# A change to a kernel

A Trainium2 kernel in raw Bass. Each change is traced through the code before it is run; then its result is given, and at the end why.

## The inputs

From the reference program:

~~~python
kernel_name = 'mk_xattn_seq_d1_seqx_r2_432b35'
~~~

The reference program's inputs, by name, type and shape:

~~~text
x: float32 [16, 256, 512]
ctx_1024: float32 [16, 256, 512]
fside_BxSx2_0: float32 [16, 256, 2]
fside_BxS2x2_0: float32 [16, 256, 2]
mask_BxS2_bf1: bool [16, 256]
L0_xattn_q_norm_g: float32 [512]
L0_xattn_q_norm_b: float32 [512]
L0_xattn_kv_norm_g: float32 [512]
L0_xattn_kv_norm_b: float32 [512]
L0_xattn_in_proj_w: float32 [1536, 512]
L0_xattn_in_proj_b: float32 [1536]
L0_xattn_out_proj_w: float32 [512, 512]
L0_xattn_out_proj_b: float32 [512]
L0_xattn_spatial_scale: float32 [16]
L0_xattn_spatial_offset: float32 [16]
L0_xattn_mlp_norm_g: float32 [512]
L0_xattn_mlp_norm_b: float32 [512]
L0_xattn_mlp_w1: float32 [2048, 512]
L0_xattn_mlp_b1: float32 [2048]
L0_xattn_mlp_w2: float32 [512, 2048]
L0_xattn_mlp_b2: float32 [512]
~~~

## The kernel

This version passes the check below. Parts that the changes do not touch are left out, as marked.

~~~python
import itertools
from contextlib import ExitStack
import concourse.bass as bass
from concourse import mybir
F32 = mybir.dt.float32
F16 = mybir.dt.float16
U8 = mybir.dt.uint8
ALU = mybir.AluOpType
ACT = mybir.ActivationFunctionType
AX = mybir.AxisListType
P = 128
LN_EPS = 1e-05
# ... lines 13 to 23 left out
    def wait_ge(self, sem, value):
        if value > self.reached.get(id(sem), 0):
            self.reached[id(sem)] = value
            self.engine.wait_ge(sem, value)
def due(slot, first, every, count):
    k, rest = divmod(slot - first, every)
    return (k,) if rest == 0 and 0 <= k < count else ()
def build_block(nc, x, ctx, tok_xy, q_xy, mask, w_qkv, w_o, w_1, w_2, cols, b_o, b_2, sp_scale, sp_offset, out, w2_dram):
    B, L, D = x.shape
    T = ctx.shape[1]
    H = sp_scale.shape[1]
    HD = D // H
    FF = w_1.shape[1]
    KT = D // P
    LC, TC = L // P, T // P
    HG, HPG = H // 4, 4
    MT = FF // P
# ... lines 41 to 44 left out
    assert (B, L, T, D, HD, KT, HG, MT) == (16, 256, 256, 512, 32, 4, 4, 16)
    es = ExitStack()
    with es:
# ... lines 48 to 60 left out
        CH, XT_RING, C_STAGES = 4, 3, 3
# ... lines 62 to 92 left out
        bias_1 = sb("bias_1", [P, MT], F32)
# ... lines 94 to 102 left out
        qk_parts = sb("qk_parts", [P, 3, 2, L], F16)
        stack = sb("stack", [P, STACK_RING, HPG, 2, L], F16)
# ... lines 105 to 140 left out
        DMA = 16
        G_Q, B_Q, G_KV, B_KV, B_IN, G_M, B_M, B_1 = 0, 4, 8, 12, 16, 28, 32, 36
        SEC_Q, SEC_K, SEC_V, SEC_O = range(4)
        ITEM, GROUP, BATCH = 1, HPG, H
        W1, W2 = range(2)
        N_CHUNKS = MT // CH
        UP = 31
        DOWN = UP + 6
        N_STEPS = B * MT
# ... lines 150 to 153 left out
        s_qk, s_qkhi, s_qklo, s_stack = sem("s_qk"), sem("s_qkhi"), sem("s_qklo"), sems("s_stack", STACK_RING)
# ... lines 155 to 161 left out
        s_hhi, s_hlo, s_ht = sem("s_hhi"), sem("s_hlo"), sems("s_ht", 2)
        s_m1, s_u, s_gelu, s_hidhi, s_hidlo, s_m2, s_out = [
            sem(n) for n in ("s_m1", "s_u", "s_gelu", "s_hidhi", "s_hidlo", "s_m2", "s_out")]
        s_w2, s_store = sems("s_w2_", W2_RING), sems("s_store", X1_RING)
        s_w, s_wk, s_wq, s_wc = sems("s_w", 2), sems("s_wk", KT), sems("s_wq", KT), [sems(f"s_wc{i}_", KT) for i in range(C_STAGES)]
        s_colsq, s_colsum, s_wsq, s_wsum, s_tot, s_tsb, s_n2, s_pow, s_gs, s_cst = [
            sem(n) for n in ("s_colsq", "s_colsum", "s_wsq", "s_wsum", "s_tot", "s_tsb", "s_n2", "s_pow", "s_gs", "s_cst")]
        s_whi, s_wlo, s_w2st, s_invw, s_wh = sem("s_whi"), sem("s_wlo"), sems("s_w2st", W2_RING), sem("s_invw"), sem("s_wh")
        s_mkept, s_tv, s_brow, s_bcol, s_brow_o, s_bo_all = sem("s_mkept"), sem("s_tv"), sem("s_brow"), sem("s_bcol"), sem("s_brow_o"), sem("s_bo_all")
        s_row, s_rowd, s_rowd_1 = sem("s_row"), sems("s_rowd", 3), sem("s_rowd_1")
        ID_ONES, ID_HALF, ID_FILL, ID_STACK = 1, 3, 4, 5
        AT = {SEC_K: 0, SEC_Q: 1, SEC_V: 2, SEC_O: 3}
        N_W, AT_W1, AT_W2 = 12, 4, 8
        WSQ = (KT, 2 * KT, 2 * KT + 1, 2 * KT + 2)
        BIAS_K, BIAS_Q, BIAS_V, BIAS_1 = 2, 4, 5, 6
        def n_steps(qkv, o, w1, w2):
            return list(itertools.accumulate(list(qkv) + [o] + 4 * [w1] + 4 * [w2]))
        WSUM = n_steps((2, 2, 1), 0, 2, 1)
        N2 = n_steps((3, 3, 3), 1, 3, 1)
# ... lines 181 to 189 stand in the diff
        def n_hi(w, k):
            return KT * w + k + 1
        def n_tile(b, n):
            return 4 * b + n + 1
        def n_half(b, tt):
            return 2 * b + tt + 1
        def n_pair(b, which):
            return 2 * b + which + 1
        def n_qk(G, which):
            return 2 * G + which + 1
        def n_stack(G):
            return 5 * DMA * (G // STACK_RING + 1)
        def n_pt(i):
            return DMA * (i // PT_RING + 1)
        QK_PROJ = -7
        V_PROJ, O_PROJ, H_APPLY = (0, 4), (23, 25), (25, 27)
        vo_uses = []
        for slot in range(FIRST_SLOT, LAST_SLOT):
            for tt in range(2):
# ... lines 209 to 219 left out
        ps_bias = {SEC_K: ps_down[0], SEC_Q: ps_down[1], SEC_V: ps_down[0]}
        ps_bias_1, ps_tot = ps_up[1], ps_up[0]
        def total_columns(w):
            return slice(0 if w == 0 else 13 + 2 * w, 14 + 2 * w if w in (AT[SEC_O],) or w >= AT_W2 else 15 + 2 * w)
        fill = attnT[:, 0, HI, 0:2, :]
        mask_kept = stack[97:97 + B, 0, 0, 0, :]
# ... lines 226 to 246 left out
        def qk_of(which):
            side = 1 - which
            his = slice(1, 3) if which else slice(0, 2)
            return ps_qk[:, which * L:(which + 1) * L], qk_parts[:, his, side, :], qk_parts[:, 0 if which else 2, side, :]
        def qk_bias(G, which):
            sec = SEC_Q if which else SEC_K
            return bias_qkv[:, sec * KT + G % HG:sec * KT + G % HG + 1]
        def w_src(sec):
            src = w_o if sec == SEC_O else w_qkv[:, sec * D:(sec + 1) * D]
            return src.rearrange("(k p) n -> p k n", p=P)
        def c_src(n, k):
            if n < N_CHUNKS:
                return w_1[k * P:(k + 1) * P, n * D:(n + 1) * D]
            m = KT * (n - N_CHUNKS) + k
            return w_2[m * P:(m + 1) * P, :]
        def staged(n, k):
            return c_stage[n % C_STAGES][:, k, :]
        def n_staged(n):
            return DMA * (n // C_STAGES + 1)
        def w2_stage(s):
            return w_2_sb[:, s % W2_RING, :, :].bitcast(F32).rearrange("p w n -> p (w n)")
        def sync_program(engine):
            e, gate = engine, Gate(engine)
            def load_tile(b, n):
                gate.wait_ge(s_xlo, n_tile(b - 1, n))
                e.dma_start(raw[:, n, :], (c_rows if n < 2 else x_rows)[b * 2 + n % 2]).then_inc(s_raw[n], DMA)
# ... lines 273 to 285 stand in the diff
                src = mask_kept[b:b + 1, :].rearrange("p (o t) -> p o t", o=1).to_broadcast([1, HPG, T])
                e.dma_start(stack[96:97, ring, :, 1, :], src).then_inc(s_stack[ring], DMA)
            def p_turn(i):
                gate.wait_ge(s_plo, i + 1)
                if i >= PT_RING:
                    gate.wait_ge(s_pv, (i - PT_RING) // 4 + 1)
                src = p_nat[:, i % NAT_RING, :, :, :].rearrange("p w c t -> p (w c t)")
                e.dma_start_transpose(pT[:, i % PT_RING, :, :], src).then_inc(s_pt[i % PT_RING], DMA)
            def bias_turn(sec):
                gate.wait_ge(s_row, AT[sec] + 1)
                e.dma_start(bias_qkv[:, sec * KT:(sec + 1) * KT], (row_q if sec == SEC_Q else row_kv)[:]).then_inc(s_rowd[sec], DMA)
            def bias_turn_1():
                gate.wait_ge(s_row, ROW_1)
                for c in range(N_CHUNKS):
                    e.dma_start(bias_1[:, c * CH:(c + 1) * CH], rows_1[32 * c:32 * c + 1, :]).then_inc(s_rowd_1, DMA)
            def keep_mask():
                gate.wait_ge(s_mrow, 2)
                e.dma_start(mask_kept, mask_row[:]).then_inc(s_mkept, DMA)
            def x_turn(b, n):
                gate.wait_ge(s_xlo, n_tile(b, n))
                if n < 2:
                    gate.wait_ge(s_qk, n_qk(4 * (b - 2) + 3, 1))
                else:
                    gate.wait_ge(s_qk, n_qk(4 * (b - 1) + 3, 0))
                    gate.wait_ge(s_v, n_half(b - 1, 1))
                e.dma_start_transpose(xT_of(b, n // 2)[:, n % 2, :, :], x_nat[:, n % 2, :, :].rearrange("p w d -> p (w d)")).then_inc(s_xt[n], DMA)
            def h_turn(b, tt):
                gate.wait_ge(s_hlo, n_half(b, tt))
                gate.wait_ge(s_m1, MT * (b - 1))
                gate.wait_ge(s_wlo, n_piece(2 * N_CHUNKS - 3, KT - 1))
                e.dma_start_transpose(hT[:, b % 2, tt, :, :], h_nat[:, tt, :, :].rearrange("p w d -> p (w d)")).then_inc(s_ht[tt], DMA)
            def load_residual(t):
# ... lines 318 to 320 left out
                if t >= KT:
                    gate.wait_ge(s_rowd_1, N_CHUNKS * DMA)
                gate.wait_ge(s_store[ring], DMA * (t // X1_RING))
                e.dma_start(x1[:, ring, :], x_rows[t]).then_inc(s_res[ring], DMA)
            def load_w2(s):
                ring = s % W2_RING
                gate.wait_ge(s_w2st[ring], DMA * ((MT - 1 - ring) // W2_RING + 1))
                gate.wait_ge(s_m2, s - W2_RING + 1)
                e.dma_start(w2_stage(s), w2_dram[s % MT]).then_inc(s_w2[ring], DMA)
# ... lines 330 to 332 left out
            def load_weight(sec):
                e.dma_start(w_stage[sec][:], w_src(sec)).then_inc(s_w[sec - SEC_V], DMA)
            def load_quarters(sec):
                for k in range(KT):
                    e.dma_start(w_stage[sec][:, k, :], w_src(sec)[:, k, :]).then_inc((s_wk if sec == SEC_K else s_wq)[k], DMA)
            def load_chunk(n, k):
                if n >= C_STAGES:
                    gate.wait_ge(s_wlo, n_piece(n - C_STAGES, k))
                    gate.wait_ge(s_brow, 3 + min(n - C_STAGES + 1, N_CHUNKS))
                e.dma_start(staged(n, k), c_src(n, k)).then_inc(s_wc[n % C_STAGES][k], DMA)
            def store_w2(s):
                gate.wait_ge(s_wlo, n_piece(N_CHUNKS, s))
                e.dma_start(w2_dram[s], w2_stage(s)).then_inc(s_w2st[s % W2_RING], DMA)
            def load_small():
                e.dma_start(scale_neg[:], sp_scale.to_broadcast([P, H])).then_inc(s_small, DMA)
                e.dma_start(offset_sb[:], sp_offset.to_broadcast([P, H])).then_inc(s_small, DMA)
                e.dma_start(q_neg[:], q_xy).then_inc(s_small, DMA)
            def load_mask():
                e.dma_start(mask_u8[:], mask).then_inc(s_mask, DMA)
            def load_out_bias():
                e.dma_start(b_o_sb[:], b_o.to_broadcast([P, D])).then_inc(s_bo, DMA)
            def load_mlp_bias():
                e.dma_start(b_2_sb[:], b_2.to_broadcast([P, D])).then_inc(s_b2, DMA)
            for slot in range(FIRST_SLOT, LAST_SLOT + 1):
                if slot == -32:
                    e.dma_start(cols_sb[:], cols).then_inc(s_cols, DMA)
# ... lines 359 to 365 stand in the diff
                    load_small()
                    load_mask()
                    load_coordinates(0)
                if slot == 0:
                    load_out_bias()
                if slot == 6:
                    load_mlp_bias()
                for sec, at_slot in ((SEC_K, -26), (SEC_Q, -19), (SEC_V, 2)):
                    if slot == at_slot:
# ... lines 375 to 384 stand in the diff
                    x_turn(b, n)
                for tt in range(LC):
                    for b in due(slot, H_APPLY[tt] + 2, BATCH, B):
                        h_turn(b, tt)
                for s in due(slot, 20, ITEM, MT):
                    store_w2(s)
                for s in due(slot, DOWN - 2, ITEM, N_STEPS):
                    load_w2(s)
                for b, n in at_tile(slot, (-33, -32, -21, -20), (-32, -32, -30, -30), (-2, -1, 2, 3), (6, 7, 11, 12)):
                    load_tile(b, n)
                for b in after_first(slot, -4, 1):
                    load_coordinates(b)
                for tt in range(LC):
                    for b in due(slot, 18 + tt, BATCH, B):
# ... lines 399 to 406 stand in the diff
        def tensor_program(engine):
            e, gate = engine, Gate(engine)
            def weight_bias(sec):
                gate.wait_ge(s_cols, DMA)
                b_ln = B_Q if sec == SEC_Q else B_KV
                if sec == SEC_V:
                    gate.wait_ge(s_row, ROW_K)
                for k in range(KT):
                    if sec == SEC_V:
                        gate.wait_ge(s_w[0], DMA)
                    else:
                        gate.wait_ge((s_wk if sec == SEC_K else s_wq)[k], DMA)
                    mm = e.matmul(ps_bias[sec][0:1, :], cols_sb[:, b_ln + k:b_ln + k + 1], w_stage[sec][:, k, :],
                                  start=(k == 0), stop=(k == KT - 1))
                mm.then_inc(s_brow)
            def w1_bias(c, k):
                gate.wait_ge(s_wc[c % C_STAGES][k], n_staged(c))
                mm = e.matmul(ps_bias_1[32 * c:32 * c + 1, :], cols_sb[:, B_M + k:B_M + k + 1], staged(c, k),
                              start=(k == 0), stop=(k == KT - 1))
                if k == KT - 1:
                    mm.then_inc(s_brow)
            def value_bias_out():
                gate.wait_ge(s_bcol, BIAS_V)
                gate.wait_ge(s_w[1], DMA)
                for k in range(KT):
                    mm = e.matmul(ps_down[0][:], bias_v[:, k, :], w_stage[SEC_O][:, k, :], start=(k == 0), stop=(k == KT - 1))
# ... lines 433 to 441 left out
            def qk_project():
                for G in range(N_HG):
                    b, hg = divmod(G, HG)
                    for which, sec in ((0, SEC_K), (1, SEC_Q)):
                        for tt in range(LC):
                            gate.wait_ge(s_xt[2 * which + tt], DMA * (b + 1))
                        gate.wait_ge(s_qklo, n_qk(G, which) - 1)
                        gate.wait_ge(s_wlo, AT[sec] + 1)
# ... lines 450 to 457 left out
            def vo_project():
                for use in vo_uses:
                    kind, b, tt = use
                    if kind == "v":
                        gate.wait_ge(s_xt[tt], DMA * (b + 1))
                        gate.wait_ge(s_wlo, AT[SEC_V] + 1)
                    else:
                        gate.wait_ge(s_alo, 4 * b + 4)
                        gate.wait_ge(s_wlo, AT[SEC_O] + 1)
                    gate.wait_ge(*vo_empty(use))
                    for k in range(KT):
                        for xp, wp in PASSES:
                            first, last = (k, xp, wp) == (0, 0, 0), (k, xp, wp) == (KT - 1,) + PASSES[-1]
                            if kind == "v":
                                mm = e.matmul(ps_vo[:], xT_of(b, 0)[:, tt, xp * KT + k, :],
                                              w_sec[SEC_V][:, wp, k, :], start=first, stop=last)
                            else:
                                mm = e.matmul(ps_vo[:], attnT[:, b % 2, xp, k, tt * P:(tt + 1) * P],
                                              w_sec[SEC_O][:, wp, k, :], start=first, stop=last)
# ... lines 477 to 479 left out
            def scores(i):
                ring, j = (i // 4) % STACK_RING, i % 4
                gate.wait_ge(s_stack[ring], n_stack(i // 4))
                gate.wait_ge(s_max, 2 * (i - 1) + 2)
                for lc in range(LC):
                    mm = e.matmul(ps_s[:, lc * T:(lc + 1) * T], stack[0:97, ring, j, 0, lc * P:(lc + 1) * P],
                                  stack[0:97, ring, j, 1, :], start=True, stop=True)
                mm.then_inc(s_score)
            def attend(G):
                b, hg = divmod(G, HG)
                for i in range(4 * G, 4 * G + HPG):
# ... lines 491 to 494 left out
                for n, (tc, pp, vp) in enumerate(rounds):
                    for j in range(HPG):
                        h = hg * HPG + j
# ... lines 498 to 501 left out
            def mlp_up(s):
                b, m = divmod(s, MT)
                for tt in range(LC):
                    gate.wait_ge(s_ht[tt], DMA * (b + 1))
                gate.wait_ge(s_wlo, n_piece(N_CHUNKS - 1, KT - 1))
# ... lines 507 to 514 left out
            def mlp_down(s):
                b, m = divmod(s, MT)
                chunk, i = divmod(s, CH)
# ... lines 518 to 520 left out
                gate.wait_ge(s_wh, 2 * N_CHUNKS * KT)
                for tt in range(LC):
                    if m == 0:
                        gate.wait_ge(s_out, 2 * (b - 1) + tt + 1)
                    for hp, wp in PASSES:
                        mm = e.matmul(ps_down[tt][:], hid[:, chunk % HID_RING, i, hp, tt * P:(tt + 1) * P], w_2_sb[:, s % W2_RING, wp, :],
                                      start=(m == 0 and (hp, wp) == PASSES[0]), stop=(m == MT - 1 and (hp, wp) == PASSES[-1]))
                mm.then_inc(s_m2)
            def clear_rows():
                e.matmul(ps_bias_1[:], w_sec[SEC_K][:, HI, 0, 0:P], w_sec[SEC_K][:, HI, 0, :], start=True, stop=True)
# ... lines 531 to 534 left out
            def keep_busy(bank, count):
                if bank is ps_down[0]:
                    gate.wait_ge(s_bo_all, 1)
                gate.wait_ge(s_wlo, AT[SEC_K] + 1)
                for _ in range(count):
                    e.matmul(bank[:], w_sec[SEC_K][:, HI, 0, 0:P], w_sec[SEC_K][:, HI, 0, :], start=True, stop=True)
# ... lines 541 to 544 left out
            for slot in range(FIRST_SLOT, LAST_SLOT + 1):
                for at_slot, count in ((-32, 10), (-30, 1), (-26, 1), (-8, 14), (-6, 6), (-2, 8)):
                    if slot == at_slot:
# ... lines 548 to 550 left out
                for sec, at_slot in ((SEC_K, -31), (SEC_Q, -29), (SEC_V, 0)):
                    if slot == at_slot:
# ... lines 553 to 557 left out
                for s in due(slot, UP, ITEM, N_STEPS):
# ... lines 559 to 563 left out
                for w in range(N_W):
                    if slot == TOTAL[w]:
                        total(w)
                for step in due(slot, 1, ITEM, MT):
                    w1_bias(*divmod(step, CH))
                for tt in range(2):
                    vo_ready += STEPS * len(due(slot, V_PROJ[tt], BATCH, B))
                    vo_ready += STEPS * len(due(slot, O_PROJ[tt], BATCH, B))
                vo_done = min(VO_FILL, vo_ready)
                for _ in range(vo_done):
                    next(vo)
                vo_ready -= vo_done
                for G in due(slot, 9, GROUP, N_HG):
                    attend(G)
                for i in due(slot, UP, ITEM, N_ITEMS - 1 - UP):
                    scores(UP + 1 + i)
                if 0 <= slot < DOWN:
                    taken = 1 + (3 if due(slot, 9, GROUP, N_HG) else 0) + (6 if slot % 2 else 0) + (6 if slot >= UP else 0)
                    taken += vo_done + (4 if due(slot, 1, ITEM, MT) else 0)
                    taken += 16 if slot in (0, 5) else 0
                    keep_busy(ps_pv if slot < 9 else ps_down[0], max(0, SLOT_STEPS - taken))
                for s in due(slot, DOWN, ITEM, N_STEPS):
# ... lines 586 to 591 stand in the diff
            def quarter_squares(sec, quarters):
                for k in quarters:
                    gate.wait_ge((s_wk if sec == SEC_K else s_wq)[k], DMA)
                    gate.wait_ge(s_wsq, KT * AT[sec] - KT + k + 1)
                    e.activation(square_out[:, k * D:(k + 1) * D], w_stage[sec][:, k, :], ACT.Square,
                                 accum_out=w_ssq[:, AT[sec], k:k + 1]).then_inc(s_wsq)
            def weight_square(sec):
                w = AT[sec]
                gate.wait_ge(s_w[sec - SEC_V], DMA)
                gate.wait_ge(s_wsq, WSQ[w - 1])
                e.activation(square_out[:], w_stage[sec][:].rearrange("p k n -> p (k n)"), ACT.Square,
                             accum_out=sums[:, 13 + 2 * w:14 + 2 * w]).then_inc(s_wsq)
            def chunk_square(n, k):
                gate.wait_ge(s_wc[n % C_STAGES][k], n_staged(n))
                gate.wait_ge(s_row, ROW_Q)
                gate.wait_ge(s_wh, KT * n + k)
                e.activation(ps_down[1][:], staged(n, k), ACT.Square, accum_out=ssq[:, KT * n + k:KT * n + k + 1]).then_inc(s_wh)
            def by_column(row):
                return row.rearrange("p (q m) -> p m q", m=KT)
            def bias_row(sec):
                gate.wait_ge(s_brow, AT[sec] + 1)
                if sec == SEC_V:
                    gate.wait_ge(s_rowd[SEC_K], DMA)
                e.activation(by_column((row_q if sec == SEC_Q else row_kv)[:]), ps_bias[sec][0:1, :].rearrange("p (m q) -> p m q", m=KT), ACT.Copy).then_inc(s_row)
            def bias_rows_1():
                gate.wait_ge(s_brow, 3 + N_CHUNKS)
# ... lines 618 to 620 left out
            def weight_hi(sec, pieces):
                gate.wait_ge(s_gs, GAINED_Q if sec == SEC_Q else GS[AT[sec]])
                for k in pieces:
                    scale = factor[:, 2:3] if sec == SEC_O else gain[:, sec, k:k + 1]
                    e.activation(w_sec[sec][:, HI, k, :], w_stage[sec][:, k, :], ACT.Copy, scale=scale).then_inc(s_whi)
            def w1_hi(c, k):
                gate.wait_ge(s_gs, GS[AT_W1 + c])
# ... lines 628 to 630 left out
            def w2_hi(s):
                c, m = divmod(s, CH)
                gate.wait_ge(s_gs, GS[AT_W2 + c])
                gate.wait_ge(s_w2st[s % W2_RING], DMA * (s // W2_RING))
                e.activation(w_2_sb[:, s % W2_RING, HI, :], staged(N_CHUNKS + c, m), ACT.Copy, scale=w_2_scale[:, c:c + 1]).then_inc(s_whi)
# ... lines 636 to 639 left out
            def qk_hi(G, which):
                gate.wait_ge(s_qk, n_qk(G, which))
                if G:
                    gate.wait_ge(s_stack[(G - 1) % STACK_RING], n_stack(G - 1))
                gate.wait_ge(s_bcol, BIAS_Q if which else BIAS_K)
                src, hi, _ = qk_of(which)
                twice = src.rearrange("p (o l) -> p o l", o=1).to_broadcast([P, 2, L])
# ... lines 647 to 654 left out
            def attn_hi(G):
                b, hg = divmod(G, HG)
# ... lines 657 to 659 left out
            def dist_square(b, c):
# ... lines 661 to 665 left out
                gate.wait_ge(s_rowd[SEC_Q], DMA)
# ... lines 667 to 674 left out
            def up_out(s):
                chunk, i = divmod(s, CH)
                gate.wait_ge(s_m1, s + 1)
                gate.wait_ge(s_hidlo, chunk - U_RING + 1)
                gate.wait_ge(s_gs, GS[AT_W1 + 3])
                gate.wait_ge(s_bcol, BIAS_1)
                gate.wait_ge(s_wlo, n_piece(2 * N_CHUNKS - 2, KT - 1))
                e.activation(u[:, chunk % U_RING, i, :], ps_up[s % 2][:, 0:L], ACT.Identity, scale=up_scale[:, chunk % N_CHUNKS:chunk % N_CHUNKS + 1],
                             bias=bias_1[:, s % MT:s % MT + 1]).then_inc(s_u)
# ... lines 684 to 687 left out
            for slot in range(FIRST_SLOT, LAST_SLOT + 1):
# ... lines 689 to 692 left out
                        qk_hi(G, which)
                for G in due(slot, 10, GROUP, N_HG):
                    if slot >= UP:
                        attn_hi(G)
                for i in due(slot, 0, ITEM, N_ITEMS):
                    exps(i)
                for G in due(slot, 10, GROUP, N_HG):
                    if slot < UP:
                        attn_hi(G)
                for s in due(slot, UP, ITEM, N_STEPS):
                    up_out(s)
                for tt in range(TC):
                    for b in due(slot, V_PROJ[tt] + 2, BATCH, B):
                        v_hi(b, tt)
                for sec, at_slot in ((SEC_K, -29), (SEC_Q, -24), (SEC_V, 1)):
                    if slot == at_slot:
                        bias_row(sec)
                if slot == 17:
                    bias_rows_1()
# ... lines 712 to 735 stand in the diff
                for chunk in due(slot, UP + CH - 1, CH, B * N_CHUNKS):
                    mlp_gelu(chunk)
                for b in after_first(slot, 2, 10):
                    dist_sqrt(b)
        def vector_program(engine):
            e, gate = engine, Gate(engine)
            def column_sums():
                gate.wait_ge(s_colsq, 1)
                e.tensor_reduce(sums[:, 0:13], cols_sq[:].rearrange("p (s k) -> p s k", k=KT), AX.X, ALU.add).then_inc(s_colsum)
            def weight_sums(w):
                gate.wait_ge(s_colsum, 1)
                square, gained = sums[:, 13 + 2 * w:14 + 2 * w], sums[:, 14 + 2 * w:15 + 2 * w]
                if w < AT_W1:
                    gate.wait_ge(s_wsq, WSQ[w])
                    if w != AT[SEC_V]:
                        e.tensor_reduce(square, w_ssq[:, w, :], AX.X, ALU.add).then_inc(s_wsum)
                        gate.wait_ge(s_wsum, WSUM[w] - 1)
                    g = 0 if w == AT[SEC_Q] else 2
                    e.tensor_tensor(gained, square, sums[:, g:g + 1], ALU.mult).then_inc(s_wsum)
                    return
                n = w - AT_W1
                gate.wait_ge(s_wh, KT * n + KT)
                e.tensor_reduce(square, ssq[:, KT * n:KT * n + KT], AX.X, ALU.add).then_inc(s_wsum)
                if w < AT_W2:
                    gate.wait_ge(s_wsum, WSUM[w] - 1)
                    e.tensor_tensor(gained, square, sums[:, 7:8], ALU.mult).then_inc(s_wsum)
            def square_norm(w):
# ... lines 763 to 767 left out
                if w == AT[SEC_O] or w >= AT_W2:
                    e.tensor_scalar(mine, square, TINY, None, ALU.max).then_inc(s_n2)
                    return
                shift, bias = {AT[SEC_K]: (3, 4 + SEC_K), AT[SEC_Q]: (1, 4 + SEC_Q), AT[SEC_V]: (3, 4 + SEC_V)}.get(w, (8, 9 + w - AT_W1))
# ... lines 772 to 777 left out
            def gains(w):
# ... lines 779 to 782 left out
                if w < AT[SEC_O]:
                    sec = {AT[s]: s for s in (SEC_K, SEC_Q, SEC_V)}[w]
                    g = G_Q if sec == SEC_Q else G_KV
                    e.tensor_scalar(gain[:, sec, :], cols_sb[:, g:g + KT], my_inv, W_SCALE, ALU.mult, ALU.mult).then_inc(s_gs)
                    if sec != SEC_V:
                        e.tensor_scalar(b_scale[:, sec:sec + 1], my_inv, A_SCALE, None, ALU.mult).then_inc(s_gs)
                elif w == AT[SEC_O]:
                    e.tensor_scalar(factor[:, 2:3], my_inv, W_SCALE_WIDE, None, ALU.mult).then_inc(s_gs)
                    e.scalar_tensor_tensor(out=factor[:, 3:4], in0=mine, scalar=1.0 / (A_SCALE * W_SCALE_WIDE),
                                           in1=norm[:, AT[SEC_V]:AT[SEC_V] + 1], op0=ALU.mult, op1=ALU.mult).then_inc(s_gs)
                elif w < AT_W2:
                    c = w - AT_W1
                    e.tensor_scalar(gain_1[:, c, :], cols_sb[:, G_M:G_M + KT], my_inv, W_SCALE_WIDE, ALU.mult, ALU.mult).then_inc(s_gs)
                    e.tensor_scalar(up_scale[:, c:c + 1], mine, 1.0 / (H_SCALE * W_SCALE_WIDE), None, ALU.mult).then_inc(s_gs)
                else:
                    c = w - AT_W2
                    e.tensor_scalar(w_2_scale[:, c:c + 1], my_inv, W_SCALE_WIDE, None, ALU.mult).then_inc(s_gs)
                    e.tensor_tensor(hid_norm[:, 0, c:c + 1], mine, norm[:, AT_W1 + c:AT_W1 + c + 1], ALU.mult).then_inc(s_gs)
            def score_factors():
                key, query = slice(AT[SEC_K], AT[SEC_K] + 1), slice(AT[SEC_Q], AT[SEC_Q] + 1)
                e.scalar_tensor_tensor(out=factor[:, 0:1], in0=norm[:, query], scalar=-SCORE_SCALE / A_SCALE ** 2,
                                       in1=norm[:, key], op0=ALU.mult, op1=ALU.mult).then_inc(s_gs)
                e.scalar_tensor_tensor(out=factor[:, 1:2], in0=inv[:, query], scalar=A_SCALE ** 2 / SCORE_SCALE,
                                       in1=inv[:, key], op0=ALU.mult, op1=ALU.mult).then_inc(s_gs)
            def hidden_norm():
                gate.wait_ge(s_gs, GS[N_W - 1])
                e.tensor_tensor(hid_norm[:, 1, :], hid_norm[:, 0, :], hid_norm[:, 0, :], ALU.mult).then_inc(s_n2)
                gate.wait_ge(s_n2, N2[-1] + 1)
                e.tensor_reduce(norm2[:, N_W:N_W + 1], hid_norm[:, 1, :], AX.X, ALU.add).then_inc(s_n2)
                gate.wait_ge(s_n2, N2[-1] + 2)
                e.tensor_scalar(norm2[:, N_W:N_W + 1], norm2[:, N_W:N_W + 1], TINY, None, ALU.max).then_inc(s_n2)
            def hidden_scales():
                gate.wait_ge(s_pow, N_W + 1)
                e.reciprocal(inv[:, N_W:N_W + 1], norm[:, N_W:N_W + 1]).then_inc(s_invw)
                gate.wait_ge(s_invw, N_W + 1)
                e.tensor_scalar(hid_scale[:], norm[:, AT_W2:N_W], inv[:, N_W:N_W + 1], A_SCALE, ALU.mult, ALU.mult).then_inc(s_gs)
                e.tensor_scalar(factor[:, 4:5], norm[:, N_W:N_W + 1], 1.0 / (A_SCALE * W_SCALE_WIDE), None, ALU.mult).then_inc(s_gs)
            def small_negate():
                gate.wait_ge(s_small, 3 * DMA)
                e.tensor_scalar(q_neg[:], q_neg[:], -1.0, None, ALU.mult).then_inc(s_cst)
            def small_scale():
                gate.wait_ge(s_gs, GS[AT[SEC_Q]])
                e.tensor_scalar(scale_neg[:], scale_neg[:], factor[:, 1:2], -1.0, ALU.mult, ALU.mult).then_inc(s_cst)
                e.tensor_scalar(offset_sb[:], offset_sb[:], factor[:, 1:2], None, ALU.mult).then_inc(s_cst)
            def bias_column(sec):
                part = slice(sec * KT, (sec + 1) * KT)
                gate.wait_ge(s_rowd[sec], DMA)
                e.tensor_tensor(bias_qkv[:, part], bias_qkv[:, part], cols_sb[:, B_IN + sec * KT:B_IN + (sec + 1) * KT], ALU.add).then_inc(s_bcol)
                gate.wait_ge(s_bcol, 2 * AT[sec] + 1)
                gate.wait_ge(s_gs, GS[AT[sec]])
                e.tensor_scalar(bias_qkv[:, part], bias_qkv[:, part], b_scale[:, sec:sec + 1], None, ALU.mult).then_inc(s_bcol)
            def bias_v_spread():
                gate.wait_ge(s_rowd[SEC_V], DMA)
                gate.wait_ge(s_wsq, WSQ[3])
                part = slice(SEC_V * KT, (SEC_V + 1) * KT)
                e.tensor_tensor(bias_qkv[:, part], bias_qkv[:, part], cols_sb[:, B_IN + SEC_V * KT:B_IN + (SEC_V + 1) * KT],
                                ALU.add).then_inc(s_tv)
                gate.wait_ge(s_tv, 1)
                e.tensor_copy(bias_v[:], bias_qkv[:, part].rearrange("p (k o) -> p k o", o=1).to_broadcast([P, KT, P])).then_inc(s_bcol)
            def bias_out():
                gate.wait_ge(s_brow_o, 1)
                gate.wait_ge(s_bo, DMA)
                e.tensor_tensor(b_o_sb[:], ps_down[0][:], b_o_sb[:], ALU.add).then_inc(s_bo_all)
            def bias1_columns():
                gate.wait_ge(s_rowd_1, N_CHUNKS * DMA)
                e.tensor_tensor(bias_1[:], bias_1[:], cols_sb[:, B_1:B_1 + MT], ALU.add).then_inc(s_bcol)
            def weight_lo(sec, pieces):
                for k in pieces:
                    gate.wait_ge(s_whi, n_hi(AT[sec], k))
                    scale = factor[:, 2:3] if sec == SEC_O else gain[:, sec, k:k + 1]
                    sub = e.scalar_tensor_tensor(out=w_sec[sec][:, LO, k, :], in0=w_stage[sec][:, k, :], scalar=scale,
                                                 in1=w_sec[sec][:, HI, k, :], op0=ALU.mult, op1=ALU.subtract)
                    if k == KT - 1:
                        sub.then_inc(s_wlo)
            def w1_lo(c, k):
                gate.wait_ge(s_whi, n_hi(AT_W1 + c, k))
# ... lines 859 to 863 left out
            def w2_lo(s):
                c, m = divmod(s, CH)
                gate.wait_ge(s_whi, n_hi(AT_W2, s))
                e.scalar_tensor_tensor(out=w_2_sb[:, s % W2_RING, LO, :], in0=staged(N_CHUNKS + c, m), scalar=w_2_scale[:, c:c + 1],
                                       in1=w_2_sb[:, s % W2_RING, HI, :], op0=ALU.mult, op1=ALU.subtract).then_inc(s_wlo)
            def masks():
                gate.wait_ge(s_mask, DMA)
                e.tensor_scalar(mask_f32[:], mask_u8[:], 0.0, -3.0e38, ALU.is_equal, ALU.mult).then_inc(s_mrow)
                gate.wait_ge(s_mrow, 1)
                e.tensor_scalar(mask_row[:], mask_f32[:], 3.0e38, None, ALU.mult).then_inc(s_mrow)
# ... lines 874 to 895 left out
            def qk_lo(G, which):
                gate.wait_ge(s_qkhi, n_qk(G, which))
                src, hi, lo = qk_of(which)
                e.scalar_tensor_tensor(out=lo, in0=src, scalar=qk_bias(G, which), in1=hi[:, 0, :], op0=ALU.add, op1=ALU.subtract).then_inc(s_qklo)
            def score_max(i):
# ... lines 901 to 904 left out
                gate.wait_ge(s_gs, GS[AT[SEC_Q]])
# ... lines 906 to 923 left out
            def attn_lo(G):
                b, hg = divmod(G, HG)
# ... lines 926 to 928 left out
            def add_residual(b, tt):
# ... lines 930 to 933 left out
                gate.wait_ge(s_gs, GS[AT[SEC_O]])
# ... lines 935 to 946 left out
            def hid_lo(chunk):
                gate.wait_ge(s_hidhi, chunk + 1)
                e.scalar_tensor_tensor(out=hid[:, chunk % HID_RING, :, LO, :], in0=u[:, chunk % U_RING, :, :], scalar=hid_scale[:, chunk % N_CHUNKS:chunk % N_CHUNKS + 1],
                                       in1=hid[:, chunk % HID_RING, :, HI, :], op0=ALU.mult, op1=ALU.subtract).then_inc(s_hidlo)
            def mlp_out(t):
                tile = x1[:, t % X1_RING, :]
                gate.wait_ge(s_m2, MT * (t // 2 + 1))
                gate.wait_ge(s_xb2, t + 1)
                e.scalar_tensor_tensor(out=tile, in0=ps_down[t % 2][:], scalar=factor[:, 4:5], in1=tile, op0=ALU.mult, op1=ALU.add).then_inc(s_out)
            for slot in range(FIRST_SLOT, LAST_SLOT + 1):
                if slot == -31:
                    column_sums()
                for i in due(slot, 0, ITEM, N_ITEMS):
                    score_max(i)
                for k in due(slot, 2, 2, N_ITEMS // 2):
                    inverse(k)
                for b, n in at_tile(slot, (-30, -29, -17, -17), (-30, -30, -28, -27), (1, 2, 4, 4), (9, 10, 15, 15)):
                    norm_stats(b, n)
                    norm_aggregate(b, n)
# ... lines 966 to 973 stand in the diff
                    if slot == NORM[w]:
                        square_norm(w)
                    if slot == GAIN[w]:
                        gains(w)
                if slot == 31:
# ... lines 979 to 994 stand in the diff
                    bias_out()
                if slot == 21:
                    bias1_columns()
                for tt in range(LC):
                    for b in due(slot, O_PROJ[tt] + 2, BATCH, B):
                        add_residual(b, tt)
                        h_stats(b, tt)
                    for b in due(slot, DOWN + MT, BATCH, B):
                        mlp_out(2 * b + tt)
                for i in due(slot, 3, ITEM, N_ITEMS):
                    p_lo(i)
                for which in range(2):
                    for G in due(slot, QK_PROJ + 2 * which + 1, GROUP, N_HG):
                        qk_lo(G, which)
                for G in due(slot, 10, GROUP, N_HG):
                    if slot >= UP:
# ... lines 1011 to 1021 stand in the diff
                for tt in range(LC):
                    for b in due(slot, H_APPLY[tt] + 1, BATCH, B):
# ... lines 1024 to 1030 stand in the diff
                for G in due(slot, 10, GROUP, N_HG):
                    if slot < UP:
                        attn_lo(G)
        def gpsimd_program(engine):
            e, gate = engine, Gate(engine)
            def norm_root(w):
                gate.wait_ge(s_n2, N2[w] if w < N_W else N2[-1] + 3)
                gate.wait_ge(s_id, ID_HALF)
                e.tensor_tensor(norm[:, w:w + 1], norm2[:, w:w + 1], half[:, 0, 0:1], ALU.pow).then_inc(s_pow)
            def norm_rstd(b, which):
                gate.wait_ge(s_ve, n_pair(b, which))
                gate.wait_ge(s_id, ID_HALF)
                gate.wait_ge(s_ap, n_tile(b - 1, 2 * which + 1))
                e.tensor_tensor(rstd[:, pair(which)], var_eps[:, pair(which)], half[:, 1, 0:2], ALU.pow).then_inc(s_rs)
            def h_rstd(b, tt):
                t = 2 * b + tt
                gate.wait_ge(s_hve, t + 1)
                gate.wait_ge(s_hap, t - 1)
                e.tensor_tensor(rstd[:, 4 + tt:5 + tt], var_eps[:, 4 + tt:5 + tt], half[:, 1, 0:1], ALU.pow).then_inc(s_hrs)
            def norm_apply(b, n):
# ... lines 1051 to 1085 left out
            def bias_tile(i):
                b, h = divmod(i, H)
# ... lines 1088 to 1092 left out
            def hid_hi(chunk):
                gate.wait_ge(s_gelu, chunk + 1)
                gate.wait_ge(s_m2, CH * (chunk - HID_RING + 1))
                gate.wait_ge(s_gs, GS_ALL)
                gate.wait_ge(s_wlo, n_piece(2 * N_CHUNKS - 1, KT - 1))
                e.tensor_scalar(hid[:, chunk % HID_RING, :, HI, :], u[:, chunk % U_RING, :, :], hid_scale[:, chunk % N_CHUNKS:chunk % N_CHUNKS + 1], 1.0,
# ... lines 1099 to 1115 left out
            e.memset(stack[96:97, :, :, 0, :], 1.0).then_inc(s_id)
            gate.wait_ge(s_id, ID_STACK)
            for slot in range(FIRST_SLOT, LAST_SLOT + 1):
                for w in range(AT_W1):
                    if slot == NORM[w]:
# ... lines 1121 to 1132 left out
                for i in due(slot, -2, ITEM, N_ITEMS):
                    bias_tile(i)
                for i in due(slot, 2, ITEM, N_ITEMS):
                    p_hi(i)
                for w in range(AT_W1, N_W):
                    if slot == NORM[w]:
# ... lines 1139 to 1143 left out
                for chunk in due(slot, UP + CH, CH, B * N_CHUNKS):
# ... lines 1145 to 1159 left out
def kernel(**inputs):
# ... lines 1161 to 1165 left out
    B, L, D = x.shape
# ... lines 1167 to 1194 left out
~~~

## The check

Each version is built for the chip and then run in the instruction-level simulator with its race detector on. The run must end, and the outputs must be finite and agree with the reference within bounds. A version can fail by a data race, a semaphore race, a deadlock, NaN or inf, wrong values, a read of memory that it has not written, or a refusal by the build. The simulator fills memory that was never written with NaN and refuses most reads of bytes that still belong to an earlier tile.

## Change 1, to the kernel above

~~~diff
--- before.py
+++ after.py
@@ -181,9 +181,9 @@
         GS = n_steps((2, 4, 1), 2, 2, 2)
         GS_ALL = GS[-1] + 2
         GAINED_Q = GS[0] + 2
-        TOTAL = (-30, -26, -3, 0) + tuple(range(0, 32, 4))
-        NORM = (-28, -24, -2, 0) + tuple(range(1, 33, 4))
-        GAIN = (-26, -22, -1, 1) + tuple(range(2, 34, 4))
+        TOTAL = (-30, -26, -3, 1) + tuple(range(1, 17, 4)) + tuple(range(16, 32, 4))
+        NORM = (-28, -24, -2, 1) + tuple(range(2, 18, 4)) + tuple(range(17, 33, 4))
+        GAIN = (-26, -22, -1, 2) + tuple(range(3, 19, 4)) + tuple(range(18, 34, 4))
         ROW_K, ROW_Q, ROW_V, ROW_1 = 1, 2, 3, 4
         def n_piece(n, k):
             return 4 + KT * n + k + 1
@@ -273,13 +273,13 @@
             def load_coordinates(b):
                 gate.wait_ge(s_sq, 4 * b)
                 e.dma_start(tok_rows[:], tok_xy[b:b + 1].to_broadcast([P, 2, T])).then_inc(s_xy, DMA)
-            def stack_copies(G):
+            def stack_copies(G, heads=range(HPG)):
                 b, ring = G // HG, G % STACK_RING
                 gate.wait_ge(s_qklo, n_qk(G, 1))
                 gate.wait_ge(s_score, 4 * (G - STACK_RING) + 4)
                 gate.wait_ge(s_mkept, DMA)
                 gate.wait_ge(s_id, ID_STACK)
-                for j in range(HPG):
+                for j in heads:
                     src = qk_parts[32 * j:32 * j + 32, :, :, :].rearrange("p r w l -> p r (w l)")
                     dst = stack[0:96, ring, j, :, :].rearrange("p w l -> p (w l)")
                     e.dma_start(dst, src).then_inc(s_stack[ring], DMA)
@@ -359,7 +359,7 @@
                 for sec, at_slot in ((SEC_K, -31), (SEC_Q, -29)):
                     if slot == at_slot:
                         load_quarters(sec)
-                for sec, at_slot in ((SEC_V, -25), (SEC_O, -14)):
+                for sec, at_slot in ((SEC_V, -25), (SEC_O, -2)):
                     if slot == at_slot:
                         load_weight(sec)
                 if slot == -28:
@@ -375,10 +375,10 @@
                         bias_turn(sec)
                 if slot == 18:
                     bias_turn_1()
-                if slot == -18:
+                if slot == -4:
                     keep_mask()
                 for G in due(slot, QK_PROJ + 4, GROUP, N_HG):
-                    stack_copies(G)
+                    stack_copies(G, range(HPG // 2) if G == 0 else range(HPG))
                 for i in due(slot, 4, ITEM, N_ITEMS):
                     p_turn(i)
                 for b, n in at_tile(slot, (-18, -17, -9, -8), (-27, -26, -20, -19), (5, 6, 8, 9), (14, 15, 23, 24)):
@@ -399,8 +399,10 @@
                         load_residual(2 * b + tt)
                     for b in due(slot, DOWN + MT + 2 + tt, BATCH, B):
                         store_out(2 * b + tt)
-                for step in due(slot, -6, ITEM, 2 * N_CHUNKS * KT):
+                for step in due(slot, -5, ITEM, MT):
                     load_chunk(*divmod(step, KT))
+                for step in due(slot, MT - 6, ITEM, MT):
+                    load_chunk(*divmod(MT + step, KT))
             for ring in range(X1_RING):
                 last = (N_TILES - 1 - ring) // X1_RING
                 e.wait_ge(s_store[ring], DMA * (last + 1))
@@ -586,6 +588,11 @@
                     mlp_down(s)
         def scalar_program(engine):
             e, gate = engine, Gate(engine)
+            def stack_copies_first():
+                gate.wait_ge(s_qklo, n_qk(0, 1))
+                for j in range(HPG // 2, HPG):
+                    src = qk_parts[32 * j:32 * j + 32, :, :, :].rearrange("p r w l -> p r (w l)")
+                    e.dma_start(stack[0:96, 0, j, :, :].rearrange("p w l -> p (w l)"), src).then_inc(s_stack[0], DMA)
             def columns_square():
                 gate.wait_ge(s_cols, DMA)
                 e.activation(cols_sq[:], cols_sb[:], ACT.Square).then_inc(s_colsq)
@@ -712,24 +719,28 @@
                 for sec, at_slot in ((SEC_K, -26), (SEC_Q, -20), (SEC_V, -1)):
                     if slot == at_slot:
                         weight_hi(sec, range(KT))
-                for half_of in due(slot, 1, ITEM, 2):
+                for half_of in due(slot, 2, ITEM, 2):
                     weight_hi(SEC_O, range(2 * half_of, 2 * half_of + 2))
                 for sec, quarters, at_slot in ((SEC_K, range(KT), -31), (SEC_Q, range(2), -30), (SEC_Q, range(2, KT), -29)):
                     if slot == at_slot:
                         quarter_squares(sec, quarters)
-                for sec, at_slot in ((SEC_V, -4), (SEC_O, 0)):
+                for sec, at_slot in ((SEC_V, -3), (SEC_O, 0)):
                     if slot == at_slot:
                         weight_square(sec)
+                if slot == -4:
+                    stack_copies_first()
                 for c in range(2):
                     if slot == -5:
                         dist_square(0, c)
                     for b in after_first(slot, -1 + c, 7 + c):
                         dist_square(b, c)
-                if slot == -4:
+                if slot == -3:
                     dist_sqrt(0)
-                for step in due(slot, -4, ITEM, 2 * N_CHUNKS * KT):
+                for step in due(slot, -3, ITEM, MT):
                     chunk_square(*divmod(step, KT))
-                for step in due(slot, 2, ITEM, MT):
+                for step in due(slot, MT - 4, ITEM, MT):
+                    chunk_square(*divmod(MT + step, KT))
+                for step in due(slot, 3, ITEM, MT):
                     w1_hi(*divmod(step, KT))
                 for s in due(slot, 18, ITEM, MT):
                     w2_hi(s)
@@ -966,8 +977,10 @@
                 for w, at_slot in ((AT[SEC_K], -29), (AT[SEC_Q], -25), (AT[SEC_V], -3)):
                     if slot == at_slot:
                         weight_sums(w)
-                for n in due(slot, 0, KT, 2 * N_CHUNKS):
-                    weight_sums(AT_W1 + n)
+                for c in due(slot, 1, KT, N_CHUNKS):
+                    weight_sums(AT_W1 + c)
+                for c in due(slot, MT, KT, N_CHUNKS):
+                    weight_sums(AT_W2 + c)
                 for b, which in at_pair(slot, (-29, -17), (-30, -27), (2, 4), (10, 15)):
                     norm_eps(b, which)
                 for w in range(N_W):
@@ -979,16 +992,15 @@
                     hidden_norm()
                 if slot == 33:
                     hidden_scales()
-                if slot == -22:
+                if slot == -26:
                     small_negate()
                 if slot == -21:
                     bias_column(SEC_K)
-                if slot == -20:
+                if slot == -5:
+                    masks()
+                    bias_column(SEC_Q)
                     score_factors()
-                    masks()
                     small_scale()
-                if slot == -5:
-                    bias_column(SEC_Q)
                 if slot == 4:
                     bias_v_spread()
                 if slot == 6:
@@ -1011,11 +1023,11 @@
                         attn_lo(G)
                 for chunk in due(slot, UP + CH + 1, CH, B * N_CHUNKS):
                     hid_lo(chunk)
-                for sec, pieces, at_slot in ((SEC_K, range(2), -23), (SEC_K, range(2, KT), -22), (SEC_Q, range(KT), -21),
+                for sec, pieces, at_slot in ((SEC_K, range(1), -23), (SEC_K, range(1, KT), -22), (SEC_Q, range(KT), -21),
                                             (SEC_V, range(KT), 0)):
                     if slot == at_slot:
                         weight_lo(sec, pieces)
-                for half_of in due(slot, 1, ITEM, 2):
+                for half_of in due(slot, 2, ITEM, 2):
                     weight_lo(SEC_O, range(2 * half_of, 2 * half_of + 2))
                 for b, n in at_tile(slot, (-19, -18, -10, -9), (-30, -27, -24, -22), (4, 5, 7, 8), (13, 14, 22, 23)):
                     x_lo(b, n)
@@ -1024,7 +1036,7 @@
                         h_lo(b, tt)
                     for b in due(slot, V_PROJ[tt] + 2, BATCH, B):
                         v_lo(b, tt)
-                for step in due(slot, 3, ITEM, MT):
+                for step in due(slot, 4, ITEM, MT):
                     w1_lo(*divmod(step, KT))
                 for s in due(slot, 19, ITEM, MT):
                     w2_lo(s)
~~~

### Trace

1. Hunks in order.
- TOTAL, NORM and GAIN: the entries for the output weight and for W1/W2 move to new slots. Semaphores s_tot, s_n2, s_pow, s_gs.
- `stack_copies` takes `heads`: stack, s_stack[ring].
- The SEC_O load moves from -14 to -2: w_stage[SEC_O], s_w[1].
- `keep_mask` moves from -18 to -4. `stack_copies` for G == 0 issues heads 0 and 1 only.
- Chunk loads split into steps from -5 and from MT-6 = 10: c_stage, s_wc.
- New `stack_copies_first` on ScalarE: heads 2 and 3, stack ring 0, s_stack[0].
- Scalar slots: weight_hi(SEC_O) at 2, weight_square(SEC_V) at -3, stack_copies_first at -4, dist_sqrt(0) at -3, chunk_square from -3 and from 12, w1_hi from 3.
- Vector weight_sums: W1 at 1, 5, 9, 13 and W2 at 16, 20, 24, 28.
- Vector: small_negate at -26. At -5: masks, bias_column(SEC_Q), score_factors, small_scale.
- Vector: weight_lo K split 1+3, weight_lo O at 2, w1_lo from 4.

2. Slot tables. TOTAL is (-30, -26, -3, 1, 1, 5, 9, 13, 16, 20, 24, 28), NORM (-28, -24, -2, 1, 2, 6, 10, 14, 17, ...), GAIN (-26, -22, -1, 2, 3, 7, 11, 15, 18, ...). Each has 12 entries, and within each the order of w never decreases. The s_gs order K, Q, V, O, W1, W2 therefore holds among the `gains` calls. Between Q (-22) and V (-1) come the two increments of score_factors.

3. Stack count for G = 0. n_stack(0) = 5*16 = 80. Sync gives 2*16 for its heads plus 16 for the mask row, and ScalarE gives 2*16, in all 80. All of them must land before a wait for 80 can pass. Destinations: sync writes stack[0:96, 0, 0..1], ScalarE stack[0:96, 0, 2..3], and the mask row goes to partition 96. mask_kept is at partitions 97 to 112, head 0. None overlap. ScalarE waits `s_qklo >= n_qk(0, 1)` = 2, which covers the source. Ring 0 has no earlier scores reader, so the missing s_score wait guards nothing at G = 0.

4. keep_mask at sync slot -4 precedes the first stack_copies at QK_PROJ + 4 = -3. It needs s_mrow 2 from `masks()`, now in vector slot -5. masks itself waits only `s_mask`, loaded around sync slot -28. This wait is satisfied if the vector engine arrives at slot -5.

5. Chunk stream. The first part loads steps 0 to 15 in slots -5 to 10, the second steps 16 to 31 from slot 10. At slot 10 step 15 goes first and step 16 = load_chunk(4, 0) second. That one waits s_wlo n_piece(1, 0) = 9, given by w1_lo step 4 at slot 8, and s_brow 3 + 2 = 5, given by w1_bias step 7 at slot 8. chunk_square covers steps 0 to 15 in slots -3 to 12 and steps 16 to 31 in 12 to 27. Its `s_wh >= KT*n + k` stays in sequence. weight_sums at slot 1 needs chunk 0, done at slot 0; at 16 it needs chunk 4, done at 15; at 28 chunk 7, done at 27. No slot is ahead of its producer here.

6. Vector slot -5. Old order: score_factors at -20, bias_column(SEC_Q) at -5. New order:
```
masks()
bias_column(SEC_Q)
score_factors()
small_scale()
```
Does bias_column need anything that score_factors gives? It has `gate.wait_ge(s_gs, GS[AT[sec]])`. AT[SEC_Q] = 1. GS = n_steps((2, 4, 1), 2, 2, 2) accumulates to 2, 6, 7, 9, 11, ... so GS[1] = 6. The wait is for s_gs >= 6.

7. What is s_gs by then? gains(0) at slot -26 increments twice (gain and b_scale): 2. gains(1) at -22 increments twice: 4. `GAINED_Q = GS[0] + 2` = 4 names this same state. The next gains call is for w = 2 at slot -1. The other two of Q's four are the two `.then_inc(s_gs)` lines of score_factors, which now come after bias_column on the same engine. So s_gs rests at 4.

8. Could another engine lift s_gs, or could the Gate skip the wait? The printed vector increments fill the table exactly: K 2, Q 2 + 2, V 1, O 2, each W1 2, each W2 2, and hidden_scales the last 2 of GS_ALL. That leaves no room for another source. Gate skips only when `value > self.reached` is false. The vector engine has asked for at most GS[0] = 2 in bias_column(SEC_K) at -21, and an earlier recorded 6 would itself need the missing increments. The wait is emitted and cannot be met.

9. The first half of bias_column(SEC_Q) waits s_rowd[SEC_Q] and then s_bcol 2*1 + 1 = 3. SEC_K gave two, and its own add gives the third. Those pass, so the stop is precisely at s_gs >= 6. Each engine has its own in-order stream, so nothing of the VectorE stream beyond it starts.

10. Spread of the stop. qk_lo(0, 1) at vector slot -4 never runs, so s_qklo stays below 2. ScalarE then stands in stack_copies_first and sync in stack_copies. Nothing else produces the two increments.

11. Earlier places before the stop. small_negate at -26 waits 3*16 on s_small, loaded at sync slot -28. weight_lo(SEC_K) with range(1) at -23 and range(1, 4) at -22 waits n_hi per piece, and only k = 3 increments s_wlo, so the count is unchanged. The SEC_O load at -2 precedes its square at 0. No race shows among these before slot -5. The omitted lines of dist_square and bias_tile cannot add to s_gs without breaking its counts.

12. Weighing: the certain fault is VectorE waiting at slot -5 for s_gs 6 while it holds the only two missing increments behind that wait. It does not depend on timing. The split stack copies and the re-timed chunk stream show nothing that is met sooner. The forecast is a hang, with s_gs at 4.

Verdict before the run: it deadlocks (chance of passing: 2 in 100).

### Result

The version deadlocked.

~~~text
DeadlockException: Deadlock detected!
simulate(): machine quiescent with 43 timeline(s) still parked — deadlock:
  core 0 I-12130: parked on SemWait { wait: SyncWait { sync_type: semaphore, id: 123, ant_name: Some("s_qklo"), wait_mode: sem_ge_imm, wait_value: Some(2), wait_reg: None }, receive_overhead_ns: 29 }
  core 0 I-164: parked on SemWait { wait: SyncWait { sync_type: semaphore, id: 123, ant_name: Some("s_qklo"), wait_mode: sem_ge_imm, wait_value: Some(2), wait_reg: None }, receive_overhead_ns: 0 }
  core 0 I-2298: parked on SemWait { wait: SyncWait { sync_type: semaphore, id: 230, ant_name: Some("s_bcol"), wait_mode: sem_ge_imm, wait_value: Some(4), wait_reg: None }, receive_overhead_ns: 8 }
  core 0 I-5083: parked on SemWait { wait: SyncWait { sync_type: semaphore, id: 218, an
~~~

## Trying a fix

Steps 6 to 8 found it: `s_gs` stays at 4 against `GS[1]` = 6. Hence the parked wait for `s_bcol` 4 (`BIAS_Q`), which needs the blocked second increment, and both for `s_qklo` 2 (step 10). The text is cut. With the wait in `bias_column(SEC_Q)` left at `GS[1]`, `score_factors()` must precede `bias_column(SEC_Q)`.

~~~diff
--- before.py
+++ after.py
@@ -999,6 +999,6 @@
                 if slot == -5:
                     masks()
+                    score_factors()
                     bias_column(SEC_Q)
-                    score_factors()
                     small_scale()
                 if slot == 4:
~~~

With `score_factors` first, VectorE itself raises `s_gs` from 4 to 6 before either wait for 6. Its inputs come from the gains of slots -26 and -22. No count or space changes. The risk is what the hang hid: the split copies, the later `masks`, and reuse of memory in left-out allocation lines. The printed counts of `s_stack`, `s_wlo` and `s_gs` agree, so a pass is likelier than a second fault. Chance of passing: 83 in 100.

The patched version passed the check.

The run confirms the reorder and shows no second fault; the patched version was not run on a chip. The patch cures the deadlock: both increments precede the wait. It gives up only the new order of two calls. The forecast's "Its inputs come from the gains" is partly false: `norm` is written by `norm_root` on GpSimd, and that `gains` writes `inv` rests on left-out lines.

## Why change 1 failed

The deciding rule, from the code: a wait must not need increments issued behind it in its own stream. In the passing kernel the same wait was safe because `score_factors()` ran at slot -20, long before `bias_column(SEC_Q)`. The debugging page of the Trainium skill lists unsatisfiable semaphore waits among the causes of hangs, so a chip would hang too (not run).

The trace in hindsight. The trace's forecast of a hang was right; steps 6 to 8 decided it.

Step 10 is likely false in "ScalarE then stands in stack_copies_first". Among the printed waits, the one on `s_bcol` fits only `qk_hi`, on ScalarE, which likely parks there first. The two on `s_qklo` then are likely those of sync's `stack_copies` and of TensorE's `qk_project` for G = 1.

Step 1 is false in that the entries for W2 move: in `TOTAL`, `NORM` and `GAIN` they keep the slots from 16, 17 and 18, and only those of the output weight and of W1 move. Step 4 is false in "masks itself waits only `s_mask`": it also has `gate.wait_ge(s_mrow, 1)`, met by its own first increment. Step 11's words on `dist_square` and `bias_tile` rest on left-out lines. The pass of the patched version settles the doubts on the split stack copies and the chunk stream in the simulator only.

To carry over. When calls on one engine are reordered, recount every cumulative semaphore wait in the moved calls and every one that counts their increments, here the one in `bias_column(SEC_Q)`, which kept its slot. Check that no increment such a wait needs is issued behind it in the same stream, or held up through another engine by it.
